# A change to a kernel

A Trainium2 kernel in Tile for eight cores. Each change is traced through the code before it is run; then its result is given, and at the end why.

## The inputs

From the reference program:

~~~python
kernel_name = 'mk_recurrent_d1_jaxref_r8_34bced'
_drawn_inputs = setup_float32
def setup_float32(seed: int=0):
    np.random.seed(seed)
    _w = jnp.asarray
    def _L0_attn_setup():
        import jax, jax.numpy as jnp
        import numpy as np
        HIDDEN = 256
        KEY = 256
        EPS = 1e-05
        key = jax.random.key(0)
        k1, k2, k3 = jax.random.split(key, 3)
        B, S = (4, 256)
        x = jax.random.normal(k1, (B, S, HIDDEN), dtype=jnp.float32)
        bq = 1.0 / np.sqrt(HIDDEN)
        qkv = jax.random.uniform(k2, (HIDDEN, KEY * 3), minval=-bq, maxval=bq, dtype=jnp.float32)
        bo = 1.0 / np.sqrt(KEY)
        o_proj = jax.random.uniform(k3, (KEY, HIDDEN), minval=-bo, maxval=bo, dtype=jnp.float32)
        gamma = jnp.ones((HIDDEN,), dtype=jnp.float32)
        beta = jnp.zeros((HIDDEN,), dtype=jnp.float32)
        return {'x': x, 'qkv': qkv, 'o_proj': o_proj, 'gamma': gamma, 'beta': beta}
    _L0_attn_in = _L0_attn_setup()
    def _L0_ffn_setup():
        import jax, jax.numpy as jnp
        import numpy as np
        B, S, H = (2, 64, 256)
        E, I, K = (64, 176, 6)
        NS = 2
        SH_I = I * NS
        key = jax.random.key(0)
        ks = jax.random.split(key, 6)
        s = 0.02
        return {'hidden_states': jax.random.normal(ks[0], (B, S, H), jnp.float32), 'gate_w': jax.random.normal(ks[1], (E, H), jnp.float32) * s, 'experts_w1': jax.random.normal(ks[2], (E, I, H), jnp.float32) * s, 'experts_w2': jax.random.normal(ks[3], (E, H, I), jnp.float32) * s, 'shared_gate_up': jax.random.normal(ks[4], (2 * SH_I, H), jnp.float32) * s, 'shared_down': jax.random.normal(ks[5], (H, SH_I), jnp.float32) * s}
    _L0_ffn_in = _L0_ffn_setup()
    _d = {'L0_attn_x': _L0_attn_in['x'], 'L0_attn_qkv': _L0_attn_in['qkv'], 'L0_attn_o_proj': _L0_attn_in['o_proj'], 'L0_attn_gamma': _L0_attn_in['gamma'], 'L0_attn_beta': _L0_attn_in['beta'], 'L0_ffn_gate_w': _L0_ffn_in['gate_w'], 'L0_ffn_experts_w1': _L0_ffn_in['experts_w1'], 'L0_ffn_experts_w2': _L0_ffn_in['experts_w2'], 'L0_ffn_shared_gate_up': _L0_ffn_in['shared_gate_up'], 'L0_ffn_shared_down': _L0_ffn_in['shared_down']}
    _x0 = _d['L0_attn_x']
    _d['L0_attn_x'] = jax.random.normal(jax.random.fold_in(jax.random.key(0), 1), (8, 256, 256), dtype=_x0.dtype)
    del _x0
    return _d
def setup_float32(seed=0):
    import zlib
    import numpy as np
    out = dict(_drawn_inputs(seed))
    spreads = {'L0_attn_gamma': (1.0, 0.6), 'L0_attn_beta': (0.0, 0.8)}
    factors = {'L0_attn_qkv': 8.0,
     'L0_attn_o_proj': 8.0,
     'L0_ffn_gate_w': 6.305,
     'L0_ffn_experts_w1': 5.911,
     'L0_ffn_experts_w2': 5.885,
     'L0_ffn_shared_gate_up': 5.643,
     'L0_ffn_shared_down': 5.642}
    for name, (base, spread) in spreads.items():
        noise = np.random.default_rng([zlib.crc32(name.encode()), seed]).standard_normal(out[name].shape)
        drawn = base * np.exp(spread * noise) if base else spread * noise
        out[name] = jnp.asarray(drawn.astype(out[name].dtype))
    for name, factor in factors.items():
        out[name] = (out[name] * factor).astype(out[name].dtype)
    return out
def setup_inputs():
    return {k: jnp.asarray(v).astype(jnp.bfloat16) for k, v in setup_float32(0).items()}
~~~

## The kernel

This version passes the check below.

~~~python
import concourse.bass as bass
import concourse.tile as tile
from concourse import mybir
from concourse.libnrt import PhysicalAddress, get_dma_mask_from_physical, logical_to_physical_core_id
from concourse.masks import make_identity
ET = mybir.EngineType
ALU = mybir.AluOpType
AF = mybir.ActivationFunctionType
AX = mybir.AxisListType
def input_shard_spec():
    eight = ("core_a", "core_b", "hbm")
    return {
        "L0_attn_x": (eight, None, None),
    }
def kernel(tc, ins, outs):
    nc = tc.nc
    f32 = mybir.dt.float32
    bf = mybir.dt.bfloat16
    x = ins["L0_attn_x"]
    w1 = ins["L0_ffn_experts_w1"]
    w2 = ins["L0_ffn_experts_w2"]
    sgu = ins["L0_ffn_shared_gate_up"]
    sdn = ins["L0_ffn_shared_down"]
    out = outs[0]
    G = [list(range(8))]
    EPS = 1e-5
    NT = 11
    from contextlib import ExitStack
    C = 48
    NG = C // 16
    with ExitStack() as es:
        sb = es.enter_context(tc.sbuf_pool(name="sb", bufs=1))
        wk = es.enter_context(tc.sbuf_pool(name="wk", bufs=3))
        ps_a = es.enter_context(tc.psum_pool(name="ps_a", bufs=1))
        ps_m = es.enter_context(tc.psum_pool(name="ps_m", bufs=6))
        def bank(shape, dt):
            return ps_m.tile(shape, dt, name="pm")
        xr = [sb.tile([128, 8, C, 2], bf, name=f"xr{j}") for j in range(8)]
        yr = [sb.tile([128, 2, NG, 256], bf, name=f"yr{t}") for t in range(4)]
        oall = [[sb.tile([128, 4, 256], bf, name=f"oall{a}{g}") for g in range(2)] for a in range(2)]
        xo = sb.tile([128, 2, 256], bf, name="xo")
        w1s = sb.tile([128, NT, 256], bf, name="w1s")
        w2s = sb.tile([128, 8, 2, 176], bf, name="w2s")
        w2t = sb.tile([128, 4, 2, 2, 64], bf, name="w2t")
        nc.vector.memset(w2t[:, :, :, :, 48:64], 0.0)
        qkv = sb.tile([128, 2, 768], bf, name="qkv")
        wo = sb.tile([128, 2, 256], bf, name="wo")
        gts = sb.tile([64, 256], bf, name="gts")
        gam = sb.tile([128, 2], bf, name="gam")
        bet = sb.tile([128, 2], bf, name="bet")
        sgs = sb.tile([128, 6, 256], bf, name="sgs")
        sds = sb.tile([128, 2, 352], bf, name="sds")
        nc.sync.dma_start(out=xo[:], in_=x[0].rearrange("(a p) h -> p a h", p=128))
        nc.scalar.dma_start(out=gts[:], in_=ins["L0_ffn_gate_w"][:, :])
        pid = nc.sync.partition_id()
        w1f = w1[bass.ds(pid * 8, 8), :, :].flatten_outer_dims()
        nc.sync.dma_start(out=w1s[:], in_=w1f.rearrange("(m p) h -> p m h", p=128))
        nc.scalar.dma_start(out=gam[:], in_=ins["L0_attn_gamma"].rearrange("(a p) -> p a", p=128))
        nc.scalar.dma_start(out=bet[:], in_=ins["L0_attn_beta"].rearrange("(a p) -> p a", p=128))
        nc.sync.dma_start(out=qkv[:], in_=ins["L0_attn_qkv"][:, :].rearrange("(a p) n -> p a n", p=128))
        nc.sync.dma_start(out=w2s[:], in_=w2[bass.ds(pid * 8, 8), :, :].rearrange("e (p q) i -> p e q i", q=2))
        w2p = w2[bass.ds(pid * 8, 8), :, 128:176].rearrange("(t u) (p q) i -> u q p t i", u=2, q=2)
        for u in range(2):
            for q in range(2):
                nc.sync.dma_start(out=w2t[:, :, q, u, 0:48], in_=w2p[u, q])
        for g in range(2):
            nc.sync.dma_start(
                out=sgs[:, 3 * g : 3 * g + 2], in_=sgu[352 * g : 352 * g + 256, :].rearrange("(m p) h -> p m h", p=128)
            )
            nc.sync.dma_start(out=sgs[0:96, 3 * g + 2], in_=sgu[352 * g + 256 : 352 * g + 352, :])
        nc.sync.dma_start(out=sds[:], in_=sdn[:, :].rearrange("(a p) i -> p a i", p=128))
        nc.sync.dma_start(out=wo[:], in_=ins["L0_attn_o_proj"][:, :].rearrange("(a p) n -> p a n", p=128))
        nc.scalar.preload_act_table(AF.Silu)
        nones = sb.tile([128, 128], bf, name="nones")
        nc.vector.memset(nones[:], -1.0)
        acc = [ps_a.tile([128, 256], f32, name=f"acc{a}") for a in range(2)]
        def warm(n):
            for _ in range(n):
                nc.tensor.matmul(acc[0][:, 0:128], lhsT=nones[:], rhs=nones[:], start=True, stop=True)
        warm(17)
        idb = sb.tile([128, 128], bf, name="idb")
        make_identity(nc, idb[:])
        idf = sb.tile([128, 128], f32, name="idf")
        make_identity(nc, idf[:])
        ones = sb.tile([128, 128], bf, name="ones")
        nc.gpsimd.memset(ones[:], 1.0)
        tri = sb.tile([128, 128], bf, name="tri")
        nc.gpsimd.affine_select(
            out=tri[:], in_=ones[:], pattern=[[1, 128]], compare_op=ALU.is_gt, fill=0.0, base=0, channel_multiplier=-1
        )
        low = sb.tile([128, 128], bf, name="low")
        nc.gpsimd.affine_select(
            out=low[:], in_=ones[:], pattern=[[-1, 128]], compare_op=ALU.is_gt, fill=0.0, base=0, channel_multiplier=1
        )
        dup = sb.tile([128, 64], bf, name="dup")
        nc.gpsimd.tensor_tensor(out=dup[:], in0=idb[:, 0:64], in1=idb[:, 64:128], op=ALU.add)
        i32 = mybir.dt.int32
        kv32 = sb.tile([128, 256], i32, name="kv32")
        nc.gpsimd.iota(kv32[0:64], pattern=[[-1, 256]], base=256, channel_multiplier=0)
        nc.gpsimd.iota(kv32[64:128], pattern=[[-128, 2], [1, 128]], base=129, channel_multiplier=0)
        keyv = sb.tile([128, 256], bf, name="keyv")
        mask = sb.tile([128, 2, 2, 64], bf, name="mask")
        xTi = sb.tile([128, 768, 2], bf, name="xTi")
        nc.vector.memset(xTi[:, 0:256], 0.0)
        nc.vector.memset(xTi[:, 512:768], 0.0)
        xTb = xTi[:, 256:512].rearrange("p t h -> p h t")
        lrep = sb.tile([128, NG, 8, 16], bf, name="lrep")
        nc.vector.memset(lrep[:], 0.0)
        cv32 = sb.tile([128, NG], i32, name="cv32")
        nc.gpsimd.iota(cv32[:], pattern=[[64, NG]], base=8, channel_multiplier=1)
        chi = sb.tile([128, 3], f32, name="chi")
        for q in range(2):
            nc.gpsimd.memset(chi[64 * q : 64 * q + 64, 0:1], -8.0 * q)
            nc.gpsimd.memset(chi[64 * q : 64 * q + 64, 1:2], 1.0 - 2 * q)
            nc.gpsimd.memset(chi[64 * q : 64 * q + 64, 2:3], 2 * q - 1.0)
        cc = es.enter_context(
            tc.collective(
                replica_groups=G,
                shared_outs=[t[:] for t in xr] + [t[:] for t in yr] + [t[:] for ts in oall for t in ts],
                sems=14,
            )
        )
        sem = cc.sems
        es.enter_context(tc.manual_schedule(engines={ET.PE, ET.Activation, ET.DVE, ET.Pool}))
        w1T = sb.tile([128, 2, NT * 128 + 16], bf, name="w1T")
        nc.vector.memset(w1T[:, :, NT * 128 :], 0.0)
        w2T = sb.tile([128, 8, 256], bf, name="w2T")
        w2Tt = sb.tile([128, 4, 256], bf, name="w2Tt")
        sgT = sb.tile([128, 2, 704], bf, name="sgT")
        sdT = sb.tile([128, 3, 256], bf, name="sdT")
        def w1_pe(m0, hhs=(0, 1), p=None):
            k = min(4, NT - m0)
            p = p or bank([128, 2, 4, 128], bf)
            for hh in hhs:
                for m in range(k):
                    nc.tensor.transpose(p[:, hh, m], w1s[:, m0 + m, 128 * hh : 128 * hh + 128], idb[:])
            return m0, k, p
        def w1_ev(mkp, copy):
            m0, k, p = mkp
            copy(out=w1T[:, :, 128 * m0 : 128 * (m0 + k)].rearrange("p a (m i) -> p a m i", i=128), in_=p[:, :, 0:k])
        def w2_go(j, copy):
            p = bank([128, 4, 256], bf)
            for e in range(4):
                for q in range(2):
                    nc.tensor.transpose(p[:, e, 128 * q : 128 * q + 128], w2s[:, j + e, q, 0:128], idb[:])
            copy(out=w2T[:, j : j + 4], in_=p[:])
        def w2_tail(copy):
            p = bank([128, 4, 256], bf)
            for t in range(4):
                for q in range(2):
                    nc.tensor.transpose(p[:, t, 128 * q : 128 * q + 128], w2t[:, t, q].rearrange("p u i -> p (u i)"), idb[:])
            copy(out=w2Tt[:], in_=p[:])
        gT = sb.tile([128, 2, 64], bf, name="gT")
        gs = sb.tile([128, 64], f32, name="gs")
        cv = sb.tile([128, NG + 2], f32, name="cv")
        sel = sb.tile([128, 8, 16, 8], bf, name="sel")
        xn = sb.tile([128, 2, 256], f32, name="xn")
        xnb = sb.tile([128, 2, 256], bf, name="xnb")
        xn2 = sb.tile([128, 2, 256], f32, name="xn2")
        xoT = sb.tile([128, 2, 256], bf, name="xoT")
        mhalf = sb.tile([128, 2, 2], f32, name="mhalf")
        nc.vector.memset(mhalf[:], -0.5)
        mv = sb.tile([128, 2, 2], f32, name="mv")
        rr = sb.tile([128, 8, 2], f32, name="rr")
        m8 = sb.tile([128, 2, 8], f32, name="m8")
        nm = sb.tile([128, 2, 4], f32, name="nm")
        lg = sb.tile([128, 2, 64], f32, name="lg")
        th = sb.tile([128, 2, 64], f32, name="th")
        dn = sb.tile([128, 2, 64], f32, name="dn")
        em = sb.tile([128, 2, 64], f32, name="em")
        pc = sb.tile([128, 2, 128], bf, name="pc")
        posm = pc[:, :, 0:64]
        cb = pc[:, :, 64:128]
        pcT = sb.tile([128, 256], bf, name="pcT")
        key = sb.tile([128, 256], bf, name="key")
        lst = sb.tile([128, C // 2], bf, name="lst")
        idx = sb.tile([128, 8, 8, NG], mybir.dt.uint16, name="idx")
        px = bank([128, 2, 256], bf)
        for a in range(2):
            for hh in range(2):
                nc.tensor.transpose(px[:, hh, 128 * a : 128 * a + 128], xo[:, a, 128 * hh : 128 * hh + 128], idb[:])
        nc.scalar.copy(out=xoT[:], in_=px[:])
        warm(4)
        pg = bank([128, 2, 64], bf)
        for hh in range(2):
            nc.tensor.transpose(pg[:, hh], gts[:, 128 * hh : 128 * hh + 128], idb[0:64, 0:64])
        nc.scalar.copy(
            out=gT[:].rearrange("p h (j r) -> p h j r", r=8), in_=pg[:].rearrange("p h (r j) -> p h j r", j=8)
        )
        pgs = bank([128, 64], f32)
        for hh in range(2):
            nc.tensor.matmul(pgs[:], lhsT=ones[:], rhs=gT[:, hh], start=hh == 0, stop=hh == 1)
        nc.scalar.copy(out=gs[:], in_=pgs[:])
        for a in range(2):
            st = wk.tile([128, 6], f32, name="st")
            nc.vector.bn_stats(out=st[:], in_=xo[:, a])
            nc.vector.bn_aggr(out=mv[:, a], in_=st[:])
        nc.vector.tensor_scalar(out=rr[:, 6], in0=mv[:, :, 1], scalar1=EPS, scalar2=None, op0=ALU.add)
        nc.vector.tensor_scalar(out=rr[:, 7], in0=mv[:, :, 1], scalar1=1.0 + EPS, scalar2=EPS * EPS, op0=ALU.mult, op1=ALU.add)
        nc.vector.tensor_scalar(out=rr[:, 4], in0=mv[:, :, 0], scalar1=-1.0, scalar2=None, op0=ALU.mult)
        nc.gpsimd.tensor_tensor(out=rr[:, 0:2], in0=rr[:, 6:8], in1=mhalf[:], op=ALU.pow)
        nc.gpsimd.tensor_tensor(out=rr[:, 2], in0=rr[:, 4], in1=rr[:, 1], op=ALU.mult)
        nc.gpsimd.tensor_tensor(out=rr[:, 5], in0=rr[:, 4], in1=rr[:, 0], op=ALU.mult)
        nc.vector.tensor_copy(out=keyv[:], in_=kv32[:])
        g32 = sb.tile([128, 4], f32, name="g32")
        cmask = sb.tile([128, 256], f32, name="cmask")
        nc.gpsimd.tensor_copy(
            out=sel[:], in_=dup[:].rearrange("p (j r) -> p j r", r=8).unsqueeze(2).to_broadcast([128, 8, 16, 8])
        )
        pls = []
        for a in range(2):
            pl = bank([128, 64], f32)
            for hh in range(2):
                nc.tensor.matmul(pl[:], lhsT=xoT[:, hh, 128 * a : 128 * a + 128], rhs=gT[:, hh], start=hh == 0, stop=hh == 1)
            pls.append(pl)
        for a in range(2):
            nc.vector.scalar_tensor_tensor(
                out=lg[:, a], in0=gs[:], scalar=rr[:, 4, a : a + 1], in1=pls[a][:], op0=ALU.mult, op1=ALU.add
            )
        warm(10)
        for a in range(2):
            nc.vector.max(out=m8[:, a], in_=lg[:, a])
        maskf = mask[:].rearrange("p s q e -> p (s q) e")
        for a in range(2):
            nc.vector.tensor_scalar(
                out=maskf[:, 1:3] if a else maskf[:, 0:4:3], in0=lg[:, a].unsqueeze(1).to_broadcast([128, 2, 64]), scalar1=m8[:, a, 5:6], scalar2=None, op0=ALU.is_ge
            )
        nc.gpsimd.tensor_copy(out=g32[:, 0:2], in_=gam[:])
        nc.gpsimd.tensor_copy(out=g32[:, 2:4], in_=bet[:])
        nc.gpsimd.memset(cmask[:], 0.0)
        nc.gpsimd.affine_select(
            out=cmask[:], in_=cmask[:], pattern=[[-1, 256]], compare_op=ALU.is_ge, fill=-1e30, base=128, channel_multiplier=1
        )
        pk = bank([128, 2, 128], bf)
        for a in range(2):
            nc.tensor.transpose(pk[:, a], mask[:, a].rearrange("p q e -> p (q e)"), idb[:])
        warm(12)
        def keys(a):
            h = slice(128 * a, 128 * a + 128)
            nc.vector.tensor_tensor(out=key[:, h], in0=pk[:, a], in1=keyv[:, h], op=ALU.mult)
        keys(0)
        tiny = [
            lambda: keys(1),
            lambda: nc.vector.tensor_scalar(out=rr[:, 6], in0=rr[:, 0], scalar1=0.5, scalar2=None, op0=ALU.mult),
            lambda: nc.vector.scalar_tensor_tensor(
                out=nm[:, :, 0], in0=m8[:, :, 0], scalar=-1.0, in1=rr[:, 6], op0=ALU.mult, op1=ALU.mult
            ),
        ]
        for n in range(NG):
            o = lst[:, 8 * n : 8 * n + 8]
            k = key[:, 0:128] if n < 2 else key[:]
            nc.vector.max(out=o, in_=k)
            if tiny:
                tiny.pop(0)()
            if n < NG - 1:
                nc.vector.match_replace(out=k, in_to_replace=o, in_values=k, imm_value=0.0)
        def lists():
            for q, (m, d) in enumerate(((-2.0, 514.0), (2.0, 0.0))):
                nc.vector.tensor_scalar(
                    out=lrep[64 * q : 64 * q + 64, :, :, 8 * q : 8 * q + 8],
                    in0=lst[64 * q : 64 * q + 64].rearrange("p (g l) -> p g l", l=8).unsqueeze(2).to_broadcast([64, NG, 8, 8]),
                    scalar1=m, scalar2=d, op0=ALU.mult, op1=ALU.add,
                )
        def lists_t():
            p = bank([128, NG, 64], f32)
            for g in range(NG):
                nc.tensor.matmul(p[:, g], lhsT=lrep[:, g].rearrange("p k l -> p (k l)"), rhs=dup[:], start=True, stop=True)
            nc.vector.tensor_copy(out=idx[:].rearrange("p j r g -> p g (j r)"), in_=p[:])
            nc.vector.tensor_scalar(out=cv32[:], in0=cv32[:], scalar1=3, scalar2=None, op0=ALU.logical_shift_right)
            nc.vector.tensor_scalar(out=cv[:, 0:NG], in0=cv32[:], scalar1=chi[:, 0:1], scalar2=None, op0=ALU.add)
            nc.vector.tensor_scalar(out=cv[:, NG : NG + 2], in0=chi[:, 1:3], scalar1=cv[:, 2:3], scalar2=None, op0=ALU.mult)
        sl = sb.tile([128, 2, 2, 64], f32, name="sl")
        mo = sb.tile([128, 3, 64], f32, name="mo")
        def positions():
            pp = bank([128, 3, 2, 64], f32)
            m = (mask[:, 0, 0], mask[:, 1, 0])
            for a in range(2):
                nc.tensor.matmul(pp[:, 0, a], lhsT=(tri, low)[a][:], rhs=m[a], start=True, stop=True)
                nc.tensor.matmul(pp[:, 1, a], lhsT=ones[:], rhs=m[a], start=True, stop=True)
                nc.tensor.matmul(pp[:, 2, a], lhsT=ones[:], rhs=m[1 - a], start=True, stop=True)
            nc.vector.tensor_scalar(out=mo[:, 0:2], in0=pp[:, 2], scalar1=16.0, scalar2=None, op0=ALU.max)
            nc.vector.scalar_tensor_tensor(out=sl[:, 1], in0=pp[:, 1], scalar=1.0, in1=mo[:, 0:2], op0=ALU.add, op1=ALU.add)
            nc.vector.scalar_tensor_tensor(
                out=sl[:, 0], in0=pp[:, 0], scalar=C // 2 - 0.5, in1=sl[:, 1], op0=ALU.is_gt, op1=ALU.mult
            )
            nc.vector.scalar_tensor_tensor(out=sl[:, 1], in0=pp[:, 0], scalar=1.0, in1=sl[:, 0], op0=ALU.add, op1=ALU.subtract)
            nc.vector.tensor_tensor(out=posm, in0=sl[:, 1], in1=mask[:, :, 0], op=ALU.mult)
        def tanhs():
            for a in range(2):
                nc.scalar.activation(out=th[:, a], in_=lg[:, a], func=AF.Tanh, scale=rr[:, 6, a : a + 1], bias=nm[:, a, 0:1])
        def weights0():
            nc.vector.tensor_scalar(out=dn[:], in0=th[:], scalar1=-1.0, scalar2=1.0, op0=ALU.mult, op1=ALU.add)
            nc.vector.reciprocal(out=dn[:], in_=dn[:])
        def weights1():
            nc.vector.scalar_tensor_tensor(out=th[:], in0=th[:], scalar=1.0, in1=dn[:], op0=ALU.add, op1=ALU.mult)
            for a in range(2):
                nc.vector.scalar_tensor_tensor(
                    out=em[:, a], in0=th[:, a], scalar=1.0, in1=mask[:, a, 0], op0=ALU.mult, op1=ALU.mult, accum_out=nm[:, a, 1:2]
                )
        def weights2():
            nc.vector.reciprocal(out=nm[:, :, 2], in_=nm[:, :, 1])
            for a in range(2):
                nc.vector.tensor_scalar(out=cb[:, a], in0=em[:, a], scalar1=nm[:, a, 2:3], scalar2=None, op0=ALU.mult)
        def weights3():
            p = bank([128, 2, 128], bf)
            for a in range(2):
                nc.tensor.transpose(p[:, a], pc[:, a], idb[:])
            nc.scalar.copy(out=pcT[:], in_=p[:].rearrange("p a t -> p (a t)"))
        f32r = mybir.dt.float32r
        xa = sb.tile([128, 2, 256], f32r, name="xa")
        qkvr = sb.tile([128, 2, 768], f32r, name="qkvr")
        qk = sb.tile([128, 2, 2, 256], f32r, name="qk")
        v = sb.tile([128, 2, 256], bf, name="v")
        pr = sb.tile([128, 2, 256], bf, name="pr")
        rs = sb.tile([128, 2], f32, name="rs")
        ri = sb.tile([128, 2], f32, name="ri")
        pT = sb.tile([128, 2, 256], bf, name="pT")
        oT = sb.tile([128, 2, 256], bf, name="oT")
        sa = sb.tile([128, 2, 256], f32, name="sa")
        def attn_x0():
            for a in range(2):
                nc.scalar.activation(
                    out=xn2[:, a], in_=xo[:, a], func=AF.Identity, scale=rr[:, 1, a : a + 1], bias=rr[:, 2, a : a + 1]
                )
        def xn_32():
            for a in range(2):
                nc.gpsimd.tensor_scalar(
                    out=xn[:, a], in0=xo[:, a], scalar1=rr[:, 0, a : a + 1], scalar2=rr[:, 5, a : a + 1], op0=ALU.mult, op1=ALU.add
                )
        def attn_x1():
            for hh in range(2):
                pt = bank([128, 256], f32)
                for a in range(2):
                    nc.tensor.transpose(pt[:, 128 * a : 128 * a + 128], xn2[:, a, 128 * hh : 128 * hh + 128], idf[:])
                nc.scalar.activation(
                    out=xa[:, hh], in_=pt[:], func=AF.Identity, scale=g32[:, hh : hh + 1], bias=g32[:, 2 + hh : 3 + hh]
                )
        def attn_x2():
            for hh in range(2):
                nc.gpsimd.tensor_copy(out=qkvr[:, hh], in_=qkv[:, hh])
        def attn_qk(j):
            p = bank([128, 2, 256], f32)
            for kt in range(2):
                for hh in range(2):
                    c0 = 256 * j + 128 * kt
                    nc.tensor.matmul(p[:, kt], lhsT=qkvr[:, hh, c0 : c0 + 128], rhs=xa[:, hh], start=hh == 0, stop=hh == 1)
            nc.scalar.copy(out=qk[:, j], in_=p[:])
        def attn_v():
            p = bank([128, 2, 256], f32)
            for a in range(2):
                for hh in range(2):
                    nc.tensor.matmul(
                        p[:, a], lhsT=xa[:, hh, 128 * a : 128 * a + 128], rhs=qkvr[:, hh, 512:768], start=hh == 0, stop=hh == 1
                    )
            nc.scalar.copy(out=v[:], in_=p[:])
        def attn_s():
            for a in range(2):
                n = 128 * (a + 1)
                p = bank([128, 256], f32)
                for kt in range(2):
                    nc.tensor.matmul(
                        p[:, 0:n], lhsT=qk[:, 0, kt, 128 * a : 128 * a + 128], rhs=qk[:, 1, kt, 0:n], start=kt == 0, stop=kt == 1
                    )
                sc = sb.tile([128, 256], f32, name=f"sc{a}")
                mx = sb.tile([128, 2], f32, name=f"mx{a}")
                nc.vector.tensor_tensor(out=sc[:, 0:n], in0=p[:, 0:n], in1=cmask[:, 256 - n : 256], op=ALU.add)
                sc_.append((sc, mx))
        def attn_m():
            for a, (sc, mx) in enumerate(sc_):
                n = 128 * (a + 1)
                nc.vector.tensor_reduce(out=mx[:, 0:1], in_=sc[:, 0:n], axis=AX.X, op=ALU.max)
                nc.vector.tensor_scalar(out=mx[:, 1:2], in0=mx[:, 0:1], scalar1=-0.0625, scalar2=None, op0=ALU.mult)
        def attn_e():
            for a, (sc, mx) in enumerate(sc_):
                n = 128 * (a + 1)
                nc.scalar.activation(
                    out=pr[:, a, 0:n], in_=sc[:, 0:n], func=AF.Exp, bias=mx[:, 1:2], scale=0.0625, accum_out=rs[:, a : a + 1]
                )
        def attn_p():
            for a in range(2):
                pq = bank([128, 2, 128], bf)
                for b in range(a + 1):
                    nc.tensor.transpose(pq[:, b], pr[:, a, 128 * b : 128 * b + 128], idb[:])
                nc.scalar.copy(out=pT[:, 0 : a + 1, 128 * a : 128 * a + 128], in_=pq[:, 0 : a + 1])
        def attn_o():
            p = bank([128, 2, 256], f32)
            for kt in range(2):
                for a in range(2):
                    for b in range(a + 1):
                        nc.tensor.matmul(
                            p[:, kt, 128 * a : 128 * a + 128],
                            lhsT=v[:, b, 128 * kt : 128 * kt + 128],
                            rhs=pT[:, b, 128 * a : 128 * a + 128],
                            start=b == 0,
                            stop=b == a,
                        )
            nc.scalar.copy(out=oT[:], in_=p[:])
        def attn_w():
            nc.vector.reciprocal(out=ri[:], in_=rs[:])
            p = bank([128, 2, 256], f32)
            for a in range(2):
                for kt in range(2):
                    nc.tensor.matmul(p[:, a], lhsT=oT[:, kt, 128 * a : 128 * a + 128], rhs=wo[:, kt], start=kt == 0, stop=kt == 1)
            for a in range(2):
                nc.vector.scalar_tensor_tensor(
                    out=sa[:, a], in0=p[:, a], scalar=ri[:, a : a + 1], in1=xn[:, a], op0=ALU.mult, op1=ALU.add
                )
        hsT = sb.tile([128, 3, 256], bf, name="hsT")
        def shared_t(g, copy):
            p = bank([128, 2, 352], bf)
            for hh in range(2):
                for m in range(3):
                    n = 128 if m < 2 else 96
                    nc.tensor.transpose(p[:, hh, 128 * m : 128 * m + n], sgs[0:n, 3 * g + m, 128 * hh : 128 * hh + 128], idb[0:n, 0:n])
            copy(out=sgT[:, :, 352 * g : 352 * g + 352], in_=p[:])
        def shared_td(copy):
            p = bank([128, 3, 256], bf)
            for m in range(3):
                n = 128 if m < 2 else 96
                for hh in range(2):
                    nc.tensor.transpose(p[0:n, m, 128 * hh : 128 * hh + 128], sds[:, hh, 128 * m : 128 * m + n], idb[:])
            for o, i in ((sdT[:, 0:2], p[:, 0:2]), (sdT[0:96, 2:3], p[0:96, 2:3])):
                copy(
                    out=o.rearrange("p m (q h) -> p m q h", q=2), in_=i.rearrange("p m (h q) -> p m q h", q=2)
                )
        sps, sgs_ = {}, {}
        def shared_p(m):
            n = 128 if m < 2 else 96
            p = bank([128, 2, 256], f32)
            for g in range(2):
                for hh in range(2):
                    c0 = 352 * g + 128 * m
                    nc.tensor.matmul(p[0:n, g], lhsT=sgT[:, hh, c0 : c0 + n], rhs=xTb[:, hh], start=hh == 0, stop=hh == 1)
            sps[m] = p
        def shared_s(m, both=True):
            n = 128 if m < 2 else 96
            sgs_[m] = wk.tile([128, 256], f32, name="sg")
            nc.scalar.activation(out=sgs_[m][0:n], in_=sps[m][0:n, 0], func=AF.Silu)
            if both:
                shared_h(m)
        def shared_h(m):
            n = 128 if m < 2 else 96
            nc.vector.tensor_tensor(out=hsT[0:n, m], in0=sgs_[m][0:n], in1=sps[m][0:n, 1], op=ALU.mult)
        def shared_d(a, stop=False):
            for m in range(3):
                n = 128 if m < 2 else 96
                nc.tensor.matmul(
                    acc[a][:], lhsT=hsT[0:n, m, 128 * a : 128 * a + 128], rhs=sdT[0:n, m], start=False, stop=stop and m == 2
                )
        swT = []
        hds, hdt, pds = {}, {}, {}
        def dispatch(j):
            xs = wk.tile([128, 8 * C, 2], bf, name="xs")
            nc.gpsimd.indirect_copy(
                out=xs[:], data=xTi[:, 255:513], idxs=idx[:, j].rearrange("p r g -> p (r g)"), i_know_this_is_slow=True
            )
            inc = cc.remote_dma_broadcast_einops(
                xr[j][:].rearrange("p r c h -> p r (c h)"),
                xs[:].rearrange("p (r c) h -> p r (c h)", r=8),
                remote_sem=sem[j],
                rearrange="R p S f -> S p R f",
            )
            return inc
        def turn(t):
            ps = [bank([128, 2, 256], f32) for _ in range(2)]
            for u in range(2):
                for s in range(2):
                    h = slice(64 * s, 64 * s + 64)
                    nc.tensor.matmul(
                        ps[s][:, u], lhsT=sel[h, 2 * t + u].rearrange("p c r -> p (c r)"), rhs=pcT[h], start=True, stop=True
                    )
            return ps
        def turn_e(ps, copies):
            w = wk.tile([128, 2, 2, 256], bf, name="cbr", bufs=4)
            for s in range(2):
                copies[s](out=w[:, s], in_=ps[s][:])
            return w
        def turn_c(w):
            o = wk.tile([128, NG, 2, 256], bf, name="swT", bufs=4)
            for g in range(2):
                nc.vector.tensor_scalar(out=o[:, g], in0=w[:, 0], scalar1=cv[:, g : g + 1], scalar2=None, op0=ALU.is_equal)
            for a in range(2):
                h = slice(128 * a, 128 * a + 128)
                nc.vector.tensor_scalar(
                    out=o[:, 2, :, h], in0=w[:, 0, :, h], scalar1=cv[:, NG + a : NG + a + 1], scalar2=None, op0=ALU.is_equal
                )
            swT.append(o)
        def turn_w(t, w, eng=nc.vector):
            o = swT[t]
            eng.tensor_tensor(out=o[:], in0=o[:], in1=w[:, 1].unsqueeze(1).to_broadcast([128, NG, 2, 256]), op=ALU.mult)
        def up_main(j):
            p = bank([128, 8, C], f32)
            for hh in range(2):
                c0 = 176 * j
                nc.tensor.matmul(p[:], lhsT=w1T[:, hh, c0 : c0 + 128], rhs=xr[j][:, :, :, hh], start=hh == 0, stop=hh == 1)
            hd = wk.tile([128, NG, 8, 16], bf, name="hd", bufs=4)
            nc.scalar.activation(
                out=hd[:].rearrange("p g r c -> p r g c"), in_=p[:].rearrange("p r (g c) -> p r g c", c=16), func=AF.Silu
            )
            hds[j] = hd
        def up_tail(t):
            p = bank([128, 8, C], f32)
            for hh in range(2):
                for u in range(2):
                    j = 2 * t + u
                    c0 = 176 * j + 128
                    nc.tensor.matmul(
                        p[64 * u : 64 * u + 64], lhsT=w1T[:, hh, c0 : c0 + 64], rhs=xr[j][:, :, :, hh], start=hh == 0, stop=hh == 1
                    )
            hd = wk.tile([128, NG, 8, 16], bf, name="hdt", bufs=2)
            nc.scalar.activation(
                out=hd[:].rearrange("p g r c -> p r g c"), in_=p[:].rearrange("p r (g c) -> p r g c", c=16), func=AF.Silu
            )
            hdt[t] = hd
        def down_out(t, u, g):
            return pds[t][u][:, g] if g < 2 else acc[u][:]
        def down_main(t):
            pds[t] = [bank([128, 2, 256], f32) for _ in range(2)]
            for u, g in ((0, 0), (0, 1), (1, 0), (1, 1), (0, 2), (1, 2)):
                nc.tensor.matmul(
                    down_out(t, u, g),
                    lhsT=hds[2 * t + u][:, g].rearrange("p r c -> p (r c)"),
                    rhs=w2T[:, 2 * t + u],
                    start=g != 1,
                    stop=False,
                )
        def down_tail(t):
            for g in range(NG):
                for u in range(2):
                    h = slice(64 * u, 64 * u + 48)
                    nc.tensor.matmul(
                        down_out(t, u, g),
                        lhsT=hdt[t][h, g].rearrange("p r c -> p (r c)"),
                        rhs=w2Tt[h, t],
                        start=False,
                        stop=g > 0,
                    )
        def send(t):
            ys = wk.tile([128, 2, NG, 256], bf, name="ys", bufs=2)
            dcopy(out=ys[:, 0, 2], in_=acc[0][:])
            acopy(out=ys[:, 1, 2], in_=acc[1][:])
            acopy(out=ys[:, 0, 0:2], in_=pds[t][0][:])
            dcopy(out=ys[:, 1, 0:2], in_=pds[t][1][:])
            inc = cc.remote_dma_broadcast_einops(
                yr[t][:].rearrange("p u g h -> p (u g h)"),
                ys[:].rearrange("p u g h -> p (u g h)"),
                remote_sem=sem[8 + t // 2],
                rearrange="R (S c) f -> S (c R) f",
            )
            if t % 2:
                cc.wait_inc(sem[8 + t // 2], 2 * inc, acquire=[yr[t - 1][:], yr[t][:]])
        def combine(j):
            for g in range(2):
                for a in range(2):
                    h = slice(64 * a, 64 * a + 64)
                    nc.tensor.matmul(
                        acc[a][:], lhsT=swT[j // 2][h, g, j % 2, 128 * a : 128 * a + 128], rhs=yr[j // 2][h, j % 2, g], start=j + g == 0, stop=False
                    )
        def combine_rest(j, a, stop=False):
            nc.tensor.matmul(
                acc[a][:], lhsT=swT[j // 2][:, 2, j % 2, 128 * a : 128 * a + 128], rhs=yr[j // 2][:, j % 2, 2], start=False, stop=stop
            )
        cnt = sb.tile([128, 66], mybir.dt.int32, name="cnt")
        ovc = sb.tile([128, 2, 64], f32, name="ovc")
        def count():
            nc.vector.tensor_tensor(
                out=mo[:, 2].rearrange("p (r j) -> p j r", j=8),
                in0=mo[:, 0].rearrange("p (j r) -> p j r", r=8),
                in1=mo[:, 1].rearrange("p (j r) -> p j r", r=8),
                op=ALU.add,
            )
            nc.vector.tensor_copy(out=cnt[:, 0:64], in_=mo[:, 2])
            nc.vector.tensor_reduce(out=cnt[:, 64:65], in_=mo[:, 2], axis=AX.X, op=ALU.max)
        def overflow():
            most = nc.values_load(cnt[0:1, 64:65], min_val=0, max_val=256)
            with tc.If(most > C):
                for a in range(2):
                    nc.vector.scalar_tensor_tensor(
                        out=ovc[:, a].rearrange("p (r j) -> p j r", j=8),
                        in0=posm[:, a].rearrange("p (j r) -> p j r", r=8),
                        scalar=-(C // 2 + 0.5),
                        in1=cb[:, a].rearrange("p (j r) -> p j r", r=8),
                        op0=ALU.is_lt,
                        op1=ALU.mult,
                    )
                ov = sb.tile([128, 2, 256], f32, name="ov")
                nc.vector.memset(ov[:], 0.0)
                w1x = sb.tile([88, 2, 256], bf, name="w1x")
                w2x = sb.tile([128, 2, 176], bf, name="w2x")
                w1y = sb.tile([128, 2, 2, 88], bf, name="w1y")
                w2y = sb.tile([88, 2, 256], bf, name="w2y")
                hx = sb.tile([88, 2, 256], bf, name="hx")
                with tc.For_i(0, 64, 1) as e:
                    here = nc.values_load(cnt[0:1, bass.ds(e, 1)], min_val=0, max_val=256)
                    with tc.If(here > C):
                        nc.sync.dma_start(out=w1x[:], in_=w1[bass.ds(e, 1), :, :].rearrange("o (m i) h -> i (o m) h", m=2))
                        nc.sync.dma_start(out=w2x[:], in_=w2[bass.ds(e, 1), :, :].rearrange("o (p q) i -> p (o q) i", q=2))
                        p = bank([128, 2, 2, 88], bf)
                        for hh in range(2):
                            for mi in range(2):
                                nc.tensor.transpose(p[:, hh, mi], w1x[:, mi, 128 * hh : 128 * hh + 128], idb[0:88, 0:88])
                        nc.vector.tensor_copy(out=w1y[:], in_=p[:])
                        p = bank([88, 2, 256], bf)
                        for mi in range(2):
                            for q in range(2):
                                nc.tensor.transpose(p[:, mi, 128 * q : 128 * q + 128], w2x[:, q, 88 * mi : 88 * mi + 88], idb[:])
                        nc.vector.tensor_copy(out=w2y[:], in_=p[:])
                        p = bank([88, 2, 256], f32)
                        for mi in range(2):
                            for hh in range(2):
                                nc.tensor.matmul(p[:, mi], lhsT=w1y[:, hh, mi], rhs=xTb[:, hh], start=hh == 0, stop=hh == 1)
                        nc.scalar.activation(out=hx[:], in_=p[:], func=AF.Silu)
                        p = bank([128, 2, 256], f32)
                        for a in range(2):
                            for mi in range(2):
                                nc.tensor.matmul(
                                    p[:, a], lhsT=hx[:, mi, 128 * a : 128 * a + 128], rhs=w2y[:, mi], start=mi == 0, stop=mi == 1
                                )
                        for a in range(2):
                            nc.vector.scalar_tensor_tensor(
                                out=ov[:, a], in0=p[:, a], scalar=ovc[:, a, bass.ds(e, 1)], in1=ov[:, a], op0=ALU.mult, op1=ALU.add
                            )
                ovb = sb.tile([128, 2, 2, 256], bf, name="ovb")
                nc.vector.tensor_copy(out=ovb[:, 0], in_=ov[:])
                nc.vector.tensor_tensor(out=ovb[:, 1], in0=ov[:], in1=ovb[:, 0], op=ALU.subtract)
                for a in range(2):
                    for s in range(2):
                        nc.tensor.matmul(acc[a][:], lhsT=idb[:], rhs=ovb[:, s, a], start=False, stop=False)
        dcopy, acopy = nc.vector.tensor_copy, nc.scalar.copy
        sc_ = []
        attn_x0()
        for a in range(2):
            nc.scalar.activation(out=xnb[:, a], in_=xo[:, a], func=AF.Identity, scale=rr[:, 0, a : a + 1], bias=rr[:, 5, a : a + 1])
        attn_x1()
        warm(10)
        attn_x2()
        px = bank([128, 2, 256], bf)
        for a in range(2):
            for hh in range(2):
                nc.tensor.transpose(px[:, hh, 128 * a : 128 * a + 128], xnb[:, a, 128 * hh : 128 * hh + 128], idb[:])
        nc.scalar.copy(out=xTb, in_=px[:])
        g0 = w1_pe(0)
        lists()
        g4 = w1_pe(4, (0,))
        tanhs()
        w1_ev(g0, nc.scalar.copy)
        lists_t()
        g4 = w1_pe(4, (1,), g4[2])
        for j in range(8):
            cc.wait_inc(sem[j], dispatch(j), acquire=[xr[j][:]])
        w1_ev(g4, nc.vector.tensor_copy)
        weights0()
        attn_qk(0)
        attn_qk(1)
        w2_go(0, acopy)
        w2_tail(dcopy)
        positions()
        shared_t(0, acopy)
        up_main(0)
        attn_s()
        attn_v()
        weights1()
        weights2()
        up_main(1)
        up_tail(0)
        w1_ev(w1_pe(8), dcopy)
        attn_m()
        up_main(2)
        weights3()
        down_main(0)
        shared_t(1, acopy)
        up_main(3)
        up_tail(1)
        down_tail(0)
        cp = turn(0)
        send(0)
        cw0 = turn_e(cp, (acopy, acopy))
        w2_go(4, dcopy)
        up_main(4)
        down_main(1)
        turn_c(cw0)
        turn_w(0, cw0)
        count()
        up_main(5)
        up_tail(2)
        down_tail(1)
        cp = turn(1)
        send(1)
        cw1 = turn_e(cp, (acopy, acopy))
        turn_c(cw1)
        turn_w(1, cw1)
        up_main(6)
        down_main(2)
        up_main(7)
        up_tail(3)
        down_tail(2)
        cp = turn(2)
        send(2)
        cw2 = turn_e(cp, (acopy, acopy))
        down_main(3)
        down_tail(3)
        cp = turn(3)
        send(3)
        for m in range(3):
            shared_p(m)
            shared_s(m, False)
        turn_c(cw2)
        turn_w(2, cw2)
        attn_e()
        cw3 = turn_e(cp, (dcopy, dcopy))
        turn_c(cw3)
        turn_w(3, cw3)
        xn_32()
        for j in range(4):
            combine(j)
        for j in range(4):
            combine_rest(j, 0)
        combine(4)
        combine(5)
        combine_rest(4, 0)
        combine_rest(5, 0)
        attn_p()
        shared_td(acopy)
        nc.scalar.preload_act_table(AF.Silu)
        for m in range(3):
            shared_h(m)
        attn_o()
        overflow()
        combine(6)
        combine(7)
        combine_rest(6, 0)
        combine_rest(7, 0)
        attn_w()
        shared_d(0, stop=True)
        for j in range(8):
            combine_rest(j, 1)
        shared_d(1, stop=True)
        obs = []
        for a in range(2):
            gg = wk.tile([128, 256], f32, name="gg", bufs=2)
            ob = wk.tile([128, 256], bf, name="ob", bufs=2)
            nc.scalar.activation(
                out=gg[:].rearrange("p (h q) -> p q h", q=2), in_=acc[a][:].rearrange("p (q h) -> p q h", q=2), func=AF.Silu
            )
            nc.vector.tensor_tensor(out=gg[:], in0=gg[:], in1=sa[:, a], op=ALU.mult)
            nc.vector.tensor_tensor(out=ob[:], in0=gg[:], in1=xo[:, a], op=ALU.add)
            obs.append(ob)
        def phys(arm, r):
            return logical_to_physical_core_id(arm.logical - arm.logical % 8 + r, arm.node_id_4)
        order = ((0, 0), (0, 1), (1, 0), (1, 1))
        for arm in tc.SwitchCoreId([ET.Pool], n=128):
            r = arm.logical % 8
            tgt = phys(arm, 0)
            pa = PhysicalAddress.from_phys(tgt, node_id=arm.node_id_4)
            mask_ = get_dma_mask_from_physical(int(arm) % 128, tgt)
            for a in range(2):
                cc.remote_dma(
                    oall[a][r // 4][:, r % 4, :], obs[a][:], remote_sem=sem[10 + 2 * a + r // 4], pid=pa.pnc, routing_id=pa.rid, dma_engine_mask=mask_
                )
            if r == 0:
                for a, g in order:
                    n = sum(bin(get_dma_mask_from_physical(phys(arm, 4 * g + q), tgt)).count("1") for q in range(4))
                    cc.wait_inc(sem[10 + 2 * a + g], n, acquire=[oall[a][g][:]])
        with tc.If(pid == 0):
            for a, g in order:
                nc.sync.dma_start(
                    out=out[4 * g : 4 * g + 4, 128 * a : 128 * a + 128, :].rearrange("r t h -> t r h"), in_=oall[a][g][:]
                )
~~~

## The check

Each version is built for the chip and then run in the instruction-level simulator with its race detector on. The run must end, and the outputs must be finite and agree with the reference within bounds. A version can fail by a data race, a semaphore race, a deadlock, NaN or inf, wrong values, a read of memory that it has not written, or a refusal by the build. The simulator fills memory that was never written with NaN and refuses most reads of bytes that still belong to an earlier tile. Tile gives a tile its slot at its first write; tiles of one tag take their slots in the order in which the code first writes them, while other ready work may be reordered; a deadlock over slots is found when the kernel is built.

## Change 1, to the kernel above

~~~diff
--- before.py
+++ after.py
@@ -401,10 +401,11 @@
             for a in range(2):
                 for kt in range(2):
                     nc.tensor.matmul(p[:, a], lhsT=oT[:, kt, 128 * a : 128 * a + 128], rhs=wo[:, kt], start=kt == 0, stop=kt == 1)
-            for a in range(2):
-                nc.vector.scalar_tensor_tensor(
-                    out=sa[:, a], in0=p[:, a], scalar=ri[:, a : a + 1], in1=xn[:, a], op0=ALU.mult, op1=ALU.add
-                )
+            return p
+        def attn_f(p, a):
+            nc.vector.scalar_tensor_tensor(
+                out=sa[:, a], in0=p[:, a], scalar=ri[:, a : a + 1], in1=xn[:, a], op0=ALU.mult, op1=ALU.add
+            )
         hsT = sb.tile([128, 3, 256], bf, name="hsT")
         def shared_t(g, copy):
             p = bank([128, 2, 352], bf)
@@ -707,30 +708,31 @@
         turn_c(cw2)
         turn_w(2, cw2)
         attn_e()
+        for j in range(4):
+            combine(j)
+        for j in range(4):
+            combine_rest(j, 0)
+        overflow()
         cw3 = turn_e(cp, (dcopy, dcopy))
         turn_c(cw3)
         turn_w(3, cw3)
         xn_32()
-        for j in range(4):
-            combine(j)
-        for j in range(4):
-            combine_rest(j, 0)
         combine(4)
         combine(5)
         combine_rest(4, 0)
         combine_rest(5, 0)
         attn_p()
         shared_td(acopy)
-        nc.scalar.preload_act_table(AF.Silu)
         for m in range(3):
             shared_h(m)
         attn_o()
-        overflow()
+        nc.scalar.preload_act_table(AF.Silu)
         combine(6)
         combine(7)
         combine_rest(6, 0)
         combine_rest(7, 0)
-        attn_w()
+        po = attn_w()
+        attn_f(po, 0)
         shared_d(0, stop=True)
         for j in range(8):
             combine_rest(j, 1)
@@ -744,6 +746,8 @@
             )
             nc.vector.tensor_tensor(out=gg[:], in0=gg[:], in1=sa[:, a], op=ALU.mult)
             nc.vector.tensor_tensor(out=ob[:], in0=gg[:], in1=xo[:, a], op=ALU.add)
+            if a == 0:
+                attn_f(po, 1)
             obs.append(ob)
         def phys(arm, r):
             return logical_to_physical_core_id(arm.logical - arm.logical % 8 + r, arm.node_id_4)
~~~

### Trace

1. The diff, hunk by hunk.
- Hunk 1: `attn_w` keeps its reciprocal and four matmuls and now ends in `return p`. The two adds move into `attn_f(p, a)`, which touches one "pm" bank, `ri`, `xn` and `sa`.
- Hunk 2a: `combine(0..3)` and `combine_rest(0..3, 0)` move ahead of `turn_e(cp, (dcopy, dcopy))`, `turn_c(cw3)`, `turn_w(3, cw3)` and `xn_32()`. They touch `acc`, `swT[0..1]` and `yr[0..1]`.
- Hunk 2b: `overflow()` moves from after `attn_o()` to directly after those combines. It touches "pm" banks, `cnt`, `posm`, `cb`, `xTb` and `acc`.
- Hunk 2c: `nc.scalar.preload_act_table(AF.Silu)` moves from after `shared_td` to after `attn_o()`.
- Hunk 2d: `po = attn_w()`, then `attn_f(po, 0)` before `shared_d(0, stop=True)`.
- Hunk 3: `attn_f(po, 1)` runs inside the final loop, after `ob` of a = 0.

2. `attn_f`, its operands. `scalar_tensor_tensor` takes one PSUM tensor, `p[:, a]`, one SBUF tensor, `xn[:, a]`, and the pointer scalar `ri[:, a : a + 1]`. This stays within the PSUM page's limit of one PSUM tensor input for a VectorE instruction. All operands start at partition 0. The name `po` is bound before both uses.

3. `attn_f`, its order. Trip a = 0 of the final loop multiplies `gg` by `sa[:, 0]`, which `attn_f(po, 0)` wrote earlier in the code. Then `ob` is written, then `attn_f(po, 1)` writes `sa[:, 1]`. Trip a = 1 reads `sa[:, 1]` afterwards. Could the bank of `po` be handed on between the two calls? After `attn_w` only `shared_d` and `combine_rest` run on PE, and both write `acc`. No `bank(...)` call follows, so the two columns of `po` survive until the second read.

4. `attn_f`, its inputs. `ri` comes from `nc.vector.reciprocal(out=ri[:], in_=rs[:])` inside `attn_w`, and `rs` from the `accum_out` of `attn_e`. `xn` is written by `xn_32()`, which still precedes `attn_w` in the code. The DVE read of `po` follows all four matmuls into that bank, and PE then works in the banks of `acc`, so no bank is shared at once.

5. Combines moved up. `combine(0)` reads `swT[0]` and `yr[0]`, and `combine(3)` reads `swT[1]` and `yr[1]`. `turn_w(0, cw0)` and `turn_w(1, cw1)` stand far earlier. `send(1)` holds `cc.wait_inc(sem[8 + t // 2], 2 * inc, acquire=[yr[t - 1][:], yr[t][:]])` for t = 1, that is sem[8] for `yr[0]` and `yr[1]`. Nothing of `swT[3]` or `yr[2..3]` is touched this early. The first reads of those, `combine(4)` and `combine(6)`, still follow `send(3)`, and `combine(6)` still follows `turn_w(3, cw3)`.

6. Does `overflow` add into an open accumulation? `combine(j)` uses `start=j + g == 0`. At j = 0, g = 0 this opens both `acc[0]` and `acc[1]`, because the loop over a is inside. By the end of `combine(3)` both banks hold partial sums with their bits set over all 256 columns. `overflow` then issues `nc.tensor.matmul(acc[a][:], lhsT=idb[:], rhs=ovb[:, s, a], start=False, stop=False)`, which adds. No later matmul into `acc` has start true. Addition in another order changes fp32 rounding only. `send(3)`, the last reader of the down results in `acc`, precedes `combine(0)`, as it did before.

7. Inputs of `overflow` at its new place. `cnt` comes from `count()`, after `turn_w(0, cw0)`. `posm` comes from `positions()`, `cb` from `weights2()`, `xTb` from the early copy out of `px`. All precede it. `ov`, `ovc` and the weight tiles are written inside. The combines, `turn_e` and `xn_32` write none of them.

8. Banks at the new place. `ps_m` has `bufs=6`, and `acc` takes the other two of eight banks. Which "pm" tiles are live when `overflow` begins? `cp` from `turn(3)` holds 2, since its reader `turn_e` now comes later. `sps[0..2]` hold 3, since `shared_h` reads `sps[m][0:n, 1]` later. `pds[3]` held 2, which `send(3)` copied out with `acopy` and `dcopy`. So 5 are live and 1 slot is free. At the old place `cp` and `sps` were already consumed, so this shortage is new.

9. Does one free slot suffice? Inside `with tc.If(here > C)` each trip asks for four banks in sequence.
- The w1 transposes fill the first, and `nc.vector.tensor_copy(out=w1y[:], in_=p[:])` reads it out.
- The w2 transposes fill the second, read out into `w2y`.
- The up matmuls fill the third, read by the Silu into `hx`.
- The down matmuls fill the fourth, read by the two adds into `ov`.

Each bank's last reader stands in the code before the next bank's first write, and no bank is needed together with another. The first trip (e = 0), a middle one (e = 32) and the last (e = 63) are alike, and each ends with its bank read out.

10. Would a slot be demanded that frees only after the block? A strict ring would run `pds[3]` A, B; `cp` C, D; `sps` E, F, A; then B, then C. C is `cp[0]`, whose reader `turn_e` stands on DVE behind the block, which would be a cycle. Tile allocates from a pool of free slots instead. The second bank then takes B again after the copy into `w1y`. With free slots the demand peaks at 6 of 6, so no cycle arises. This remains the tightest place.

11. Before the block: `shared_p(2)` is the third `sps` bank and takes a slot freed by `send(3)`, whose copies depend on `down_tail(3)`, already earlier on PE. `attn_e` takes no bank. After the block `turn_e` frees 2, so `attn_p`, `shared_td` and `attn_o` proceed, with `shared_h` freeing 3 more.

12. Remote traffic. The four sends are issued before `overflow`, so a core that takes the branch does not hold back the `yr` data its peers wait for. The wait on sem[9] is declared in `send(3)`, still ahead of the block, and the wait's reader `combine(4)` follows. Remote writes into `yr[2..3]` may land during the loop, but nothing in the block touches those tiles. The lines that place `wait_inc` on an engine are not printed.

13. Activation table. `attn_e` uses Exp, and the Silu inside `overflow` no longer has the preload in front. The Trainium skill's ScalarE page says the back end puts a load before every activation that needs one. `attn_e` itself has no preload in the printed code and relies on the same. The copies in `attn_p`, `shared_td` and `attn_o` are in every set. The preload now precedes the final Silu.

14. Weighing. Operands, first writes and accumulation flags hold. The riskiest new access is the second bank inside `overflow` while `cp` and `sps` hold five slots; `nc.vector.tensor_copy(out=w1y[:], in_=p[:])` closes it by freeing the one remaining slot. The residual risk is a slot deadlock at build. The forecast is a pass.

Verdict before the run: it passes the check (chance of passing: 82 in 100).

### Result

The version deadlocked.

~~~text
concourse.bass_interp.DeadlockException: Deadlock detected!
Tile pm_853 (needed by I-814, BassTileConditionalBlock from kernel.py::577) is waiting for a slot of tag 'pm' (without tag= or offset=, a tile's tag is its name) of pool 'ps_m' (bufs=6); only 5 of that tag's slots are held (by pm_738, pm_739, pm_751, pm_758, pm_765), but this control-flow block can't start until as many are free as its body uses.
If the tiles on a line above must be live at the same time, raise bufs= for their tag or give some of them another tag.
Core 0, ins I-886, InstTensorCopy from kernel.py::477 deadlocked waiting for instruction I-814, BassTileConditionalBlock from kernel.py::577 to start in instruction I-886
Core 0, ins I-887, InstTensorCopy from kernel.py::477 deadlocked waiting for instruction I-886, InstTensorCopy from kernel.py::477 to start in instruction I-887
Core 0, ins I-889, InstTensorScalarPtr from kernel.py::482 deadlocked waiting for instruction I-886, InstTensorCopy from kernel.py::477 to complete in instruction I-889
Core 0, ins I-889, InstTensorScalarPtr from kernel.py::482 deadlocked waiting for instruction I-887, InstTensorCopy from kernel.py::477 to start in instruction I-889
Core 0, ins I-890, InstTensorScalarPtr from kernel.py::482 deadlocked waiting for instruction I-889, InstTensorScalarPtr from kernel.py::482 to start in instruction I-890
Core 0, ins I-891, InstTensorScalarPtr from kernel.py::485 deadlocked waiting for instruction I-886, InstTensorCopy from kernel.py::477 to complete in instruction I-891
Core 0, ins I-891, InstTensorScalarPtr from kernel.py::485 deadlocked waiting for instruction I-890, InstTensorScalarPtr from kernel.py::482 to start in instruction I-891
Core 0, ins I-892, InstTensorScalarPtr from kernel.py::485 deadlocked waiting for instruction I-886, InstTensorCopy from kernel.py::477 to complete in instruction I-892
Core 0, ins I-892, InstTensorScalarPtr from kernels/tile_
~~~

## Trying a fix

The message says that I-814, the conditional block, needs `pm_853` and that five of the six `pm` slots are held, by `pm_738`, `pm_739`, `pm_751`, `pm_758` and `pm_765`. These are likely the two banks of `cp` and the three of `sps`, the count of step 8. The block starts only when as many slots are free as its body uses, so one free slot reused in turn does not admit it. Moving `overflow()` above `turn_e` and `shared_h` set this off: the copies I-886 and I-887 wait for I-814, which waits for slots their side must free. The message is cut at its end. The body writes four `bank` tiles, so a repair has to free at least three more slots before the block. Draining both `cp` and `sps` there frees all six. The later `If` and switch blocks use no `pm` tile.

~~~diff
--- before.py
+++ after.py
@@ -713,6 +713,8 @@
         for j in range(4):
             combine_rest(j, 0)
+        cw3 = turn_e(cp, (dcopy, dcopy))
+        for m in range(3):
+            shared_h(m)
         overflow()
-        cw3 = turn_e(cp, (dcopy, dcopy))
         turn_c(cw3)
         turn_w(3, cw3)
@@ -724,6 +726,4 @@
         attn_p()
         shared_td(acopy)
-        for m in range(3):
-            shared_h(m)
         attn_o()
         nc.scalar.preload_act_table(AF.Silu)
~~~

The two `turn_e` copies and the three `shared_h` products read tiles produced earlier, so they can finish before the block and leave six slots free for its four tiles. `cbr` has four slots for four tiles, `sg` three for three, and `hsT` is a single tile whose readers come later. The remaining risk is a second fault around the earlier block, such as the still pending sem[9] wait, that the deadlock hid. None shows in the code, so a pass is expected. Chance of passing: 88 in 100.

The patched version passed the check.

The run confirms that draining `cp` and `sps` before the block cures the deadlock for the check; the patched version was not run on a chip. "at least three more slots" is not shown: the message proves only that the body needs more than one. The patch gives up `turn_e` and `shared_h` behind the block; neither move was tested alone, and either might suffice.

## Why change 1 failed

The deciding rule is in the message: the control-flow block "can't start until as many are free as its body uses". Taking turns in one slot inside the body does not meet it, and how many slots Tile charges for the four `bank(...)` calls is not printed.

DVE is under `tc.manual_schedule`, so readers written behind the block stay there. In the first kernel `overflow()` stood after the last reads of `cp` and `sps`.

On a chip. The build stops while the instructions are being ordered, so no program exists and nothing reaches a chip.

The trace in hindsight. Step 8 counted correctly: five live, one free. Step 9 then asked only whether the four banks could take turns in that slot ("no bank is needed together with another"). It assumed that a slot is taken tile by tile inside the block, and never checked that an `If` block is scheduled as a discrete unit.

Step 10 found the true edge, `turn_e` on DVE behind the block, and dismissed it with "Tile allocates from a pool of free slots instead". Its "the demand peaks at 6 of 6" rests on step 9's unchecked one-slot need. Step 11 lets `turn_e` free slots "After the block", which presumes that the block starts. Step 14 closes on the `w1y` copy, but no instruction inside the block can help it start.

To carry over. When a control-flow block, such as a `tc.If`, that allocates tiles is moved under a manual schedule, count the slots of its tag still held at the new place, and require the body's need to be free before the block starts. Readers written after it on an engine that the block uses and that the manual schedule orders cannot free any of them.
